# Rescheduling the one-time weight folding between TensorE and VectorE in the first pipeline step

A Trainium2 kernel in raw Bass, reviewed for correctness before it was run.

## The reference

~~~python
import numpy as np
import jax
import jax.numpy as jnp
def _softmax(x, axis=-1):
    return jax.nn.softmax(x, axis=axis)
def _gelu(x):
    return jax.nn.gelu(x, approximate=True)
def _silu(x):
    return jax.nn.silu(x)
def _sigmoid(x):
    return jax.nn.sigmoid(x)
def _layernorm(x, axis=-1, eps=1e-05):
    m = jnp.mean(x, axis=axis, keepdims=True)
    v = jnp.var(x, axis=axis, keepdims=True)
    return (x - m) / jnp.sqrt(v + eps)
def _scatter_add(tgt, idx, src, axis=0):
    return tgt.at[idx].add(src)
def _segment_sum(src, seg, n):
    return jax.ops.segment_sum(src, seg, n)
kernel_name = 'mk_lm_tower_d1_tok_ids1024_r4_56763c'
def setup_inputs(seed: int=0):
    np.random.seed(seed)
    _w = jnp.asarray
    def _rec_inputs():
        import jax
        import jax.numpy as jnp
        _rk = jax.random.key(seed)
        x = jax.random.randint(jax.random.fold_in(_rk, 1), (8, 1024), 0, 199957, jnp.int32)
        return x
    x = _rec_inputs()
    def _L0_tok_setup():
        import jax, jax.numpy as jnp
        import numpy as np
        CUTOFF_ENDS = [0, 12500, 25000, 45000, 50000]
        D_EMBED = 256
        D_PROJ = 256
        DIV_VAL = 4
        N_CLUSTERS = 4
        EMB_SCALE = D_PROJ ** 0.5
        key = jax.random.key(seed)
        ks = jax.random.split(key, 1 + 2 * N_CLUSTERS)
        inp = jax.random.randint(ks[0], (8, 512), 0, CUTOFF_ENDS[-1])
        d = {'inp': inp}
        for i in range(N_CLUSTERS):
            d_i = D_EMBED // DIV_VAL ** i
            size = CUTOFF_ENDS[i + 1] - CUTOFF_ENDS[i]
            d[f'emb{i}'] = jax.random.normal(ks[1 + i], (size, d_i), dtype=jnp.float32) * 0.02
            d[f'proj{i}'] = jax.random.normal(ks[1 + N_CLUSTERS + i], (D_PROJ, d_i), dtype=jnp.float32) * 0.02
        return d
    _L0_tok_all = _L0_tok_setup()
    _L0_tok_in = {k: v for k, v in _L0_tok_all.items() if k in ('emb0', 'emb1', 'emb2', 'emb3', 'proj0', 'proj1', 'proj2', 'proj3')}
    del _L0_tok_all
    def _L0_attn_setup():
        import jax, jax.numpy as jnp
        import numpy as np
        import math
        D = 256
        CHUNK = 64
        B = 4
        S = 1024
        def _layernorm(x, g, b, eps=1e-05):
            mu = jnp.mean(x, axis=-1, keepdims=True)
            var = jnp.mean((x - mu) ** 2, axis=-1, keepdims=True)
            return (x - mu) * jax.lax.rsqrt(var + eps) * g + b
        key = jax.random.key(seed)
        ks = jax.random.split(key, 8)
        lin = lambda k: jax.random.normal(k, (D, D), jnp.float32) * 0.02
        return {'x': jax.random.normal(ks[0], (B, S, D), jnp.float32), 'Wk': lin(ks[1]), 'bk': jnp.zeros((D,), jnp.float32), 'Wv': lin(ks[2]), 'bv': jnp.zeros((D,), jnp.float32), 'Wq': lin(ks[3]), 'bq': jnp.zeros((D,), jnp.float32), 'Wkp': lin(ks[4]), 'bkp': jnp.zeros((D,), jnp.float32), 'Wqp': lin(ks[5]), 'bqp': jnp.zeros((D,), jnp.float32), 'phase_scale': jnp.ones((D,), jnp.float32) * math.pi, 'ln_g': jnp.ones((D,), jnp.float32), 'ln_b': jnp.zeros((D,), jnp.float32), 'Wo': lin(ks[6]), 'bo': jnp.zeros((D,), jnp.float32)}
    _L0_attn_all = _L0_attn_setup()
    _L0_attn_in = {k: v for k, v in _L0_attn_all.items() if k in ('Wk', 'bk', 'Wv', 'bv', 'Wq', 'bq', 'Wkp', 'bkp', 'Wqp', 'bqp', 'phase_scale', 'ln_g', 'ln_b', 'Wo', 'bo')}
    del _L0_attn_all
    def _L0_ffn_setup():
        import jax, jax.numpy as jnp
        import numpy as np
        LN_EPS = 1e-05
        def layer_norm(x, g, b):
            mu = jnp.mean(x, axis=-1, keepdims=True)
            var = jnp.var(x, axis=-1, keepdims=True)
            return (x - mu) / jnp.sqrt(var + LN_EPS) * g + b
        def balanced_assignment(scores):
            T, E = scores.shape
            C = T // E
            taken = jnp.zeros((T,), dtype=bool)
            parts = []
            for e in range(E):
                s = jnp.where(taken, -jnp.inf, scores[:, e])
                _, idx = jax.lax.top_k(s, C)
                parts.append(idx)
                taken = taken.at[idx].set(True)
            return jnp.concatenate(parts)
        key = jax.random.key(seed)
        ks = jax.random.split(key, 4)
        B, S, D, F, E = (4, 512, 256, 1024, 8)
        return {'x': jax.random.normal(ks[0], (B, S, D), dtype=jnp.float32), 'centroids': jax.random.normal(ks[1], (E, D), dtype=jnp.float32) * 0.1, 'ln_g': jnp.ones((D,), dtype=jnp.float32), 'ln_b': jnp.zeros((D,), dtype=jnp.float32), 'w1': jax.random.normal(ks[2], (E, D, F), dtype=jnp.float32) * 0.02, 'b1': jnp.zeros((E, F), dtype=jnp.float32), 'w2': jax.random.normal(ks[3], (E, F, D), dtype=jnp.float32) * 0.02, 'b2': jnp.zeros((E, D), dtype=jnp.float32)}
    _L0_ffn_all = _L0_ffn_setup()
    _L0_ffn_in = {k: v for k, v in _L0_ffn_all.items() if k in ('centroids', 'ln_g', 'ln_b', 'w1', 'b1', 'w2', 'b2')}
    del _L0_ffn_all
    return {'x': x, 'L0_tok_emb0': _L0_tok_in['emb0'], 'L0_tok_emb1': _L0_tok_in['emb1'], 'L0_tok_emb2': _L0_tok_in['emb2'], 'L0_tok_emb3': _L0_tok_in['emb3'], 'L0_tok_proj0': _L0_tok_in['proj0'], 'L0_tok_proj1': _L0_tok_in['proj1'], 'L0_tok_proj2': _L0_tok_in['proj2'], 'L0_tok_proj3': _L0_tok_in['proj3'], 'L0_attn_Wk': _L0_attn_in['Wk'], 'L0_attn_bk': _L0_attn_in['bk'], 'L0_attn_Wv': _L0_attn_in['Wv'], 'L0_attn_bv': _L0_attn_in['bv'], 'L0_attn_Wq': _L0_attn_in['Wq'], 'L0_attn_bq': _L0_attn_in['bq'], 'L0_attn_Wkp': _L0_attn_in['Wkp'], 'L0_attn_bkp': _L0_attn_in['bkp'], 'L0_attn_Wqp': _L0_attn_in['Wqp'], 'L0_attn_bqp': _L0_attn_in['bqp'], 'L0_attn_phase_scale': _L0_attn_in['phase_scale'], 'L0_attn_ln_g': _L0_attn_in['ln_g'], 'L0_attn_ln_b': _L0_attn_in['ln_b'], 'L0_attn_Wo': _L0_attn_in['Wo'], 'L0_attn_bo': _L0_attn_in['bo'], 'L0_ffn_centroids': _L0_ffn_in['centroids'], 'L0_ffn_ln_g': _L0_ffn_in['ln_g'], 'L0_ffn_ln_b': _L0_ffn_in['ln_b'], 'L0_ffn_w1': _L0_ffn_in['w1'], 'L0_ffn_b1': _L0_ffn_in['b1'], 'L0_ffn_w2': _L0_ffn_in['w2'], 'L0_ffn_b2': _L0_ffn_in['b2']}
def reference(x, L0_tok_emb0, L0_tok_emb1, L0_tok_emb2, L0_tok_emb3, L0_tok_proj0, L0_tok_proj1, L0_tok_proj2, L0_tok_proj3, L0_attn_Wk, L0_attn_bk, L0_attn_Wv, L0_attn_bv, L0_attn_Wq, L0_attn_bq, L0_attn_Wkp, L0_attn_bkp, L0_attn_Wqp, L0_attn_bqp, L0_attn_phase_scale, L0_attn_ln_g, L0_attn_ln_b, L0_attn_Wo, L0_attn_bo, L0_ffn_centroids, L0_ffn_ln_g, L0_ffn_ln_b, L0_ffn_w1, L0_ffn_b1, L0_ffn_w2, L0_ffn_b2):
    import jax
    import jax.numpy as jnp
    def _L0_tok_ref(inp, emb0, emb1, emb2, emb3, proj0, proj1, proj2, proj3):
        import jax, jax.numpy as jnp
        import numpy as np
        CUTOFF_ENDS = [0, 12500, 25000, 45000, 50000]
        D_EMBED = 256
        D_PROJ = 256
        DIV_VAL = 4
        N_CLUSTERS = 4
        EMB_SCALE = D_PROJ ** 0.5
        tables = [emb0, emb1, emb2, emb3]
        projs = [proj0, proj1, proj2, proj3]
        flat = inp.reshape(-1)
        out = jnp.zeros((flat.shape[0], D_PROJ), dtype=jnp.float32)
        for i in range(N_CLUSTERS):
            l_idx, r_idx = (CUTOFF_ENDS[i], CUTOFF_ENDS[i + 1])
            mask = (flat >= l_idx) & (flat < r_idx)
            idx = jnp.clip(flat - l_idx, 0, r_idx - l_idx - 1)
            e = jnp.einsum('nd,pd->np', tables[i][idx], projs[i])
            out = jnp.where(mask[:, None], e, out)
        out = out.reshape(*inp.shape, D_PROJ) * jnp.float32(EMB_SCALE)
        return out
    def _L0_attn_ref(x, Wk, bk, Wv, bv, Wq, bq, Wkp, bkp, Wqp, bqp, phase_scale, ln_g, ln_b, Wo, bo):
        import jax, jax.numpy as jnp
        import numpy as np
        import math
        D = 256
        CHUNK = 64
        B = 4
        S = 1024
        def _layernorm(x, g, b, eps=1e-05):
            mu = jnp.mean(x, axis=-1, keepdims=True)
            var = jnp.mean((x - mu) ** 2, axis=-1, keepdims=True)
            return (x - mu) * jax.lax.rsqrt(var + eps) * g + b
        batch, seq_len, dim = x.shape
        key = jnp.einsum('bsd,ed->bse', x, Wk) + bk
        value = jnp.einsum('bsd,ed->bse', x, Wv) + bv
        query = jnp.einsum('bsd,ed->bse', x, Wq) + bq
        key_phase = jnp.tanh(jnp.einsum('bsd,ed->bse', key, Wkp) + bkp) * phase_scale
        query_phase = jnp.tanh(jnp.einsum('bsd,ed->bse', query, Wqp) + bqp) * phase_scale
        bound_real = value * jnp.cos(key_phase)
        bound_imag = value * jnp.sin(key_phase)
        pad_len = -seq_len % CHUNK
        if pad_len > 0:
            pad = ((0, 0), (0, pad_len), (0, 0))
            bound_real = jnp.pad(bound_real, pad)
            bound_imag = jnp.pad(bound_imag, pad)
            query_phase = jnp.pad(query_phase, pad)
        padded_len = seq_len + pad_len
        nc = padded_len // CHUNK
        br = bound_real.reshape(batch, nc, CHUNK, dim)
        bi = bound_imag.reshape(batch, nc, CHUNK, dim)
        qp = query_phase.reshape(batch, nc, CHUNK, dim)
        mem_real = jnp.cumsum(br, axis=2)
        mem_imag = jnp.cumsum(bi, axis=2)
        retrieved = mem_real * jnp.cos(qp) + mem_imag * jnp.sin(qp)
        retrieved = retrieved.reshape(batch, padded_len, dim)[:, :seq_len]
        retrieved = retrieved / math.sqrt(dim)
        out = jnp.einsum('bsd,ed->bse', _layernorm(retrieved, ln_g, ln_b), Wo) + bo
        return x + out
    def _L0_ffn_ref(x, centroids, ln_g, ln_b, w1, b1, w2, b2):
        import jax, jax.numpy as jnp
        import numpy as np
        LN_EPS = 1e-05
        def layer_norm(x, g, b):
            mu = jnp.mean(x, axis=-1, keepdims=True)
            var = jnp.var(x, axis=-1, keepdims=True)
            return (x - mu) / jnp.sqrt(var + LN_EPS) * g + b
        def balanced_assignment(scores):
            T, E = scores.shape
            C = T // E
            taken = jnp.zeros((T,), dtype=bool)
            parts = []
            for e in range(E):
                s = jnp.where(taken, -jnp.inf, scores[:, e])
                _, idx = jax.lax.top_k(s, C)
                parts.append(idx)
                taken = taken.at[idx].set(True)
            return jnp.concatenate(parts)
        D = x.shape[-1]
        feat = x.reshape(-1, D)
        T = feat.shape[0]
        E = centroids.shape[0]
        C = T // E
        norm = layer_norm(feat, ln_g, ln_b)
        scores = jax.lax.stop_gradient(norm @ centroids.T)
        sort_by_expert = balanced_assignment(scores)
        routed = feat[sort_by_expert].reshape(E, C, D)
        h = layer_norm(routed, ln_g, ln_b)
        h = jax.nn.gelu(jnp.einsum('ecd,edf->ecf', h, w1) + b1[:, None, :])
        h = jnp.einsum('ecf,efd->ecd', h, w2) + b2[:, None, :]
        out = routed + h
        inv = jnp.zeros((T,), dtype=jnp.int32).at[sort_by_expert].set(jnp.arange(T, dtype=jnp.int32))
        return out.reshape(T, D)[inv].reshape(x.shape)
    h = _L0_tok_ref(x, L0_tok_emb0, L0_tok_emb1, L0_tok_emb2, L0_tok_emb3, L0_tok_proj0, L0_tok_proj1, L0_tok_proj2, L0_tok_proj3)
    h = h + _L0_attn_ref(_layernorm(h, axis=-1), L0_attn_Wk, L0_attn_bk, L0_attn_Wv, L0_attn_bv, L0_attn_Wq, L0_attn_bq, L0_attn_Wkp, L0_attn_bkp, L0_attn_Wqp, L0_attn_bqp, L0_attn_phase_scale, L0_attn_ln_g, L0_attn_ln_b, L0_attn_Wo, L0_attn_bo)
    h = h + _L0_ffn_ref(_layernorm(h, axis=-1), L0_ffn_centroids, L0_ffn_ln_g, L0_ffn_ln_b, L0_ffn_w1, L0_ffn_b1, L0_ffn_w2, L0_ffn_b2)
    return h
_drawn_inputs = setup_inputs
def setup_inputs(seed=0):
    import zlib
    import numpy as np
    out = dict(_drawn_inputs(seed))
    spreads = {'L0_attn_bk': (0.0, 0.1),
     'L0_attn_bv': (0.0, 0.1),
     'L0_attn_bq': (0.0, 0.1),
     'L0_attn_bkp': (0.0, 0.1),
     'L0_attn_bqp': (0.0, 0.1),
     'L0_attn_phase_scale': (3.1415927410125732, 0.2),
     'L0_attn_ln_g': (1.0, 0.2),
     'L0_attn_ln_b': (0.0, 0.1),
     'L0_attn_bo': (0.0, 0.1),
     'L0_ffn_ln_g': (1.0, 0.2),
     'L0_ffn_ln_b': (0.0, 0.8),
     'L0_ffn_b1': (0.0, 0.337),
     'L0_ffn_b2': (0.0, 0.1)}
    factors = {}
    for name, (base, spread) in spreads.items():
        noise = np.random.default_rng([zlib.crc32(name.encode()), seed]).standard_normal(out[name].shape)
        drawn = base * np.exp(spread * noise) if base else spread * noise
        out[name] = jnp.asarray(drawn.astype(out[name].dtype))
    for name, factor in factors.items():
        out[name] = (out[name] * factor).astype(out[name].dtype)
    return out
~~~

## The kernel before

This version passed the check below.

Parts that the change does not touch are left out, as marked.

~~~python
from collections import namedtuple
from contextlib import ExitStack
import math
import concourse.bass as bass
from concourse import mybir
F32 = mybir.dt.float32
BF16 = mybir.dt.bfloat16
I32 = mybir.dt.int32
F32R = mybir.dt.float32r
U32 = mybir.dt.uint32
ALU = mybir.AluOpType
ACT = mybir.ActivationFunctionType
AX = mybir.AxisListType
P = 128
D = 256
KC = D // P
SUBS = 4
MT = SUBS * P
CHUNK = 64
EPS = 1e-5
ROW = D + 4
STEPS = 11
BIG = -3.0e38
Macro = namedtuple("Macro", "n half b")
def tower(nc, t):
    T = t["tok"].shape[0] * t["tok"].shape[1]
    NT = T // P
    NM = T // MT
    V, W = t["table"].shape
    E, _, F = t["w1"].shape
    C = T // E
    FC = F // P
    CT_ = C // P
    WCH = [(a, min(P, W - a)) for a in range(0, W, P)]
    assert C % MT == 0 and C // MT == 2 and W <= 3 * P
    h1_rows = nc.dram_tensor("h1_rows", (T, ROW), F32, kind="Internal").ap()
    ctx = ExitStack()
    with ctx:
        def sb(name, shape, dt=F32):
            return ctx.enter_context(nc.sbuf_tensor(name, shape, dt))
        def sem(name):
            return ctx.enter_context(nc.semaphore(name))
        banks = [ctx.enter_context(nc.psum_tensor(f"bank{i}", [P, 512], F32)) for i in range(8)]
# ... lines 44 to 62 left out
        BK, BV, BQ, BKP, BQP, PS, LG, LB, FG, FB = range(10)
# ... lines 64 to 122 left out
        def sba(name, shape, dt=F32):
            return phase.enter_context(nc.sbuf_tensor(name, shape, dt))
# ... lines 125 to 128 left out
        wk, wq, wkpT, wqpT, woT, gwo = (raw[:, n * KC * D:(n + 1) * KC * D].rearrange("p (k n) -> p k n", k=KC)
                                        for n in range(6))
        whi = sba("whi", [P, 3, KC, D], F32R)
        wlo = sba("wlo", [P, 3, KC, D], F32R)
        wv = sba("wv", [P, KC, D])
        wout = sba("wout", [P, KC, D])
        lnb_bc = sba("lnb_bc", [P, KC, P])
# ... lines 136 to 158 left out
        onehot = sb("onehot", [P, P, NT], BF16)
        names = """tok_loaded proj_loaded wts_loaded consts vec_loaded prep_dve prep_pe row_ready cur_ready
            eT_psum eT_ready h0_psum h0_stats h0_meanvar h0_steps h0_scales xhat_ready r0_ready r1_ready
            xT_psum xhi_ready xlo_ready kqv_psum tanh_done turn_whole turn_frac turn_abs sin_ready cos_ready
# ... lines 163 to 168 left out
        S = namedtuple("Sems", names)(*[sem(n) for n in names])
# ... lines 170 to 175 left out
        SCALED = len(WCH)
        OPERANDS = SCALED + 1 + 2 * KC
        FOLDED = OPERANDS + 3 * KC + 1 + 6 * KC
        constants = [0]
        def pipeline(eng, step):
            def at(n, half, b):
                return Macro(n, half, b)
            def static(u):
                return Macro(u, u // 2, u % 2) if 0 <= u < NM else None
            for u in range(4):
                step(static(u), static(u - 1), static(u - 2), static(u - 3), static(u + 1))
# ... lines 187 to 200 left out
        def wait_after(eng, s, v):
            if not isinstance(v, int) or v > 0:
                eng.wait_ge(s, v)
        @block.sync
        def _(sp):
# ... lines 206 to 208 left out
            for dst, name in ((wk, "wk"), (wq, "wq"), (wkpT, "wkpT"), (wqpT, "wqpT"), (woT, "woT")):
                sp.dma_start(dst[:, :, :], t[name].rearrange("(k p) n -> p k n", p=P)).then_inc(S.wts_loaded, 16)
            sp.dma_start(wv[:, :, :], t["wvT"].rearrange("(k p) n -> p k n", p=P)).then_inc(S.wts_loaded, 16)
            sp.dma_start(centT[:, :, :], t["centT"].rearrange("(k p) n -> p k n", p=P)).then_inc(S.wts_loaded, 16)
            sp.dma_start(bo_bc[:, :], t["bo"].partition_broadcast(P)).then_inc(S.wts_loaded, 16)
# ... lines 214 to 235 left out
        def _(pl):
# ... lines 237 to 266 left out
            def gather_rows(m):
                if isinstance(m.n, int):
                    src = row_of[:, m.n * SUBS:m.n * SUBS + SUBS]
                else:
                    src = row_of[:, bass.ds(m.n * SUBS, SUBS)]
                wait_after(pl, S.eT_psum, SUBS * (m.n - 1))
                if not isinstance(m.n, int) or m.n >= 2:
                    pl.wait_ge(e_rows[m.b], 16 * SUBS * m.half)
                if not isinstance(m.n, int) or m.n >= 1:
                    pl.wait_ge(e_rows[1 - m.b], 16 * SUBS * (m.half + m.b))
                pl.tensor_copy(cur[:, :], src).then_inc(S.cur_ready, 1)
# ... lines 278 to 308 left out
            def row_scalars(m):
# ... lines 310 to 322 left out
                link(pl.tensor_tensor(nm, mean, minus1[:, :], ALU.mult))
                if not isinstance(m.n, int) or m.n >= 2:
                    pl.wait_ge(h_stored[m.b], 16 * m.half)
                link(pl.tensor_tensor(out[0], rs, rs2, ALU.mult))
# ... lines 327 to 333 left out
            def step(embed, memory, mix, route, gather):
                if memory:
                    if isinstance(memory.n, int) and memory.n == 0:
                        pl.wait_ge(S.prep_dve, FOLDED)
                    add_crow(memory, 0)
# ... lines 339 to 365 left out
            def low_w1(e, b, c):
                pl.wait_ge(S.w1hi_ready, 2 * e + c + 1)
                pl.tensor_tensor(w1lo[:, b, c, :], w1s[:, b, c, :], w1hi[:, b, c, :], ALU.subtract
                                 ).then_inc(S.w1lo_ready, 1)
            low_w1(0, 0, 0)
# ... lines 371 to 388 left out
        def _(ac):
# ... lines 390 to 424 left out
            def sincos(m, kq):
                if kq == 0:
                    wait_after(ac, S.bound_ready, 4 * m.n)
                else:
                    wait_after(ac, S.retrieved, m.n)
                ac.wait_ge(S.turn_frac, 4 * m.n + 2 * kq + 2)
# ... lines 431 to 493 left out
            def evac_nbT(k, first):
                for c in range(KC):
                    ac.wait_ge(S.nbT_psum, 2 * k + c + 1)
                    if c == 0 and not first:
                        ac.wait_ge(S.nlo_ready, 2 * k)
                    ac.activation(nbT[:, c, :], banks[5 + c][:, :], ACT.Identity, scale=vecs[:, FG, c:c + 1],
                                  bias=vecs[:, FB, c:c + 1]).then_inc(S.nbT_ready, 1)
                for c in range(KC):
                    ac.wait_ge(S.nbT_ready, 2 * k + c + 1)
                    if c == 0 and not first:
                        ac.wait_ge(S.mm1_psum, FC * k)
                    ac.activation(nhi[:, c, :], nbT[:, c, :], ACT.Copy).then_inc(S.nhi_ready, 1)
# ... lines 506 to 513 left out
            evac_nbT(0, True)
            def expert(e, half, b, more, more2):
                gelus(2 * e, b)
                if more:
                    round_w1(half + b, 1 - b, 0)
                normalise(2 * e + 1, 1, e)
                evac_nbT(2 * e + 1, False)
                gelus(2 * e + 1, b)
                if more:
                    round_w1(half + b, 1 - b, 1)
                    normalise(2 * e + 2, 0, e + 1)
                    evac_nbT(2 * e + 2, False)
            experts(ac, expert)
        @block.vector
        def _(ve):
            pc = [0]
            def prep(ins):
                pc[0] += 1
                ins.then_inc(S.prep_dve, 1)
                ve.wait_ge(S.prep_dve, pc[0])
            ve.wait_ge(S.tok_loaded, 16)
            rows = V - 1
            def rl(ins, n):
                ins.then_inc(S.row_ready, 1)
                ve.wait_ge(S.row_ready, n)
            rl(ve.tensor_scalar(tokf[:, :], tok[:, :], float(-rows), None, ALU.add), 1)
            rl(ve.tensor_scalar(tokm[:, :], tokf[:, :], float(-rows), None, ALU.is_ge), 2)
            rl(ve.scalar_tensor_tensor(tokm[:, :], tokf[:, :], 0.0, tokm[:, :], ALU.is_lt, ALU.mult), 3)
            ve.tensor_tensor(tokf[:, :], tokf[:, :], tokm[:, :], ALU.mult).then_inc(S.sel_init, 1)
            ve.wait_ge(S.sel_init, 1)
            rl(ve.tensor_scalar(row_of[:, :], tokf[:, :], float(rows), None, ALU.add), 4)
            def scale_projection():
                ve.wait_ge(S.proj_loaded, 16 * len(WCH))
                for k, (a, n) in enumerate(WCH):
                    prep(ve.tensor_scalar(proj[0:n, k, :], proj[0:n, k, :], math.sqrt(D), None, ALU.mult))
            def prepare_operands():
                ve.wait_ge(S.wts_loaded, 16 * 8)
                ve.wait_ge(S.vec_loaded, 16)
                ve.wait_ge(S.consts, constants[0])
                prep(ve.tensor_scalar(turns_of[:, :], vecs[:, PS, :], 1.0 / (2 * math.pi), None, ALU.mult))
                for k in range(KC):
                    prep(ve.tensor_scalar(gwo[:, k, :], woT[:, k, :], vecs[:, LG, k:k + 1], None, ALU.mult))
                    prep(ve.tensor_scalar(lnb_bc[:, k, :], ones[:, :], vecs[:, LB, k:k + 1], None, ALU.mult))
            def save_folded():
                ve.wait_ge(S.prep_pe, 4)
                for n in range(3):
                    for k in range(KC):
                        w = wv[:, k, :] if n == 2 else banks[4 + n][:, k * D:(k + 1) * D]
                        prep(ve.tensor_copy(whi[:, n, k, :], w))
                        prep(ve.tensor_tensor(wlo[:, n, k, :], w, whi[:, n, k, :], ALU.subtract))
                for n in range(2):
                    for k in range(KC):
                        prep(ve.tensor_tensor(fbias[:, n, k:k + 1], banks[6][:, 2 * n + k:2 * n + k + 1],
                                              vecs[:, BKP + n, k:k + 1], ALU.add))
                for k in range(KC):
                    prep(ve.tensor_tensor(wout[:, k, :], gwo[:, k, :], banks[3][:, 0:D], ALU.subtract))
                prep(ve.tensor_tensor(crow[:, :], bo_bc[:, :], banks[3][:, D:2 * D], ALU.add))
            def search_constants():
                prep(ve.tensor_copy(iota_b[:, :], iota_i[:, :]))
                prep(ve.tensor_copy(part_f[:, :], part_i[:, :]))
                prep(ve.tensor_copy(tile_f[:, :], iota_i[:, 0:NT]))
                prep(ve.tensor_copy(digits_f[:, :], digits_i[:, :]))
                for v in range(1, STEPS):
                    prep(ve.tensor_scalar(steps[:, v, :], digits_f[:, 0:7], float(1 << (30 - 3 * v)), None, ALU.mult))
                for n, bits in enumerate((1 << 30, 0, 1 << 30)):
                    if n != 1:
                        prep(ve.tensor_scalar(flips[:, n:n + 1], digits_f[:, 0:1], float(bits), None, ALU.mult))
                prep(ve.tensor_scalar(flips[:, 1:2].bitcast(I32), digits_f[:, 0:1], -float(1 << 30), None, ALU.mult))
                prep(ve.tensor_scalar(flips[:, 1:2].bitcast(I32), flips[:, 1:2].bitcast(I32), (1 << 31) - 1, None,
                                      ALU.bitwise_xor))
            def stats(m, subs, psum_sem, stat_sem, mv_sem, src, st, mv):
                for s in subs:
                    if s % 2 == 0:
                        ve.wait_ge(psum_sem, SUBS * m.n + s + 2)
                    ve.bn_stats(st[:, s, :], src(s)).then_inc(stat_sem, 1)
                ve.wait_ge(stat_sem, SUBS * m.n + subs[-1] + 1)
                ve.sem_inc(S.dve_go, 1)
                for s in subs:
                    ve.bn_aggr(mv[:, s, :], st[:, s, :]).then_inc(mv_sem, 1)
            def pair_of(bank, s):
                return banks[bank][:, (s % 2) * D:(s % 2 + 1) * D]
            def embed_stats(m, pair):
                stats(m, [2 * pair, 2 * pair + 1], S.h0_psum, S.h0_stats, S.h0_meanvar,
                      lambda s: pair_of(2, s), st_e, mv_e)
            def low_xT(m):
                for k in range(KC):
                    ve.wait_ge(S.xhi_ready, 2 * m.n + k + 1)
                    ve.tensor_tensor(xlo[:, k, :], banks[3 + k][:, :], xhi[:, k, :], ALU.subtract
                                     ).then_inc(S.xlo_ready, 1)
            def phase_turns(m, kq):
                for c in range(KC):
                    a = slice(c * MT, (c + 1) * MT)
                    n = 2 * kq + c
# ... lines 607 to 610 left out
                if kq == 0:
                    wait_after(ve, S.sin_ready, 2 * m.n - 1)
                else:
                    wait_after(ve, S.sin_ready, 2 * m.n)
                for c in range(KC):
# ... lines 616 to 618 left out
                    ve.scalar_tensor_tensor(frac[:, kq, a], tanh_[:, kq, a], turns_of[:, c:c + 1], turns[:, a],
                                            ALU.mult, ALU.subtract).then_inc(S.turn_frac, 1)
                ve.wait_ge(S.turn_frac, 4 * m.n + 2 * kq + 2)
                wait_after(ve, S.cos_ready, 2 * m.n + kq)
# ... lines 623 to 639 left out
                wait_after(ve, S.retrieved, m.n)
                ve.wait_ge(S.mem_ready, 2 * m.n + 2)
                ve.wait_ge(S.cos_ready, 2 * m.n + 2)
                ve.tensor_tensor(part[:, 0, :], mem[:, 0, :], cos_[:, 1, :], ALU.mult).then_inc(S.mr_cos, 1)
            def retrieve(m):
                ve.wait_ge(S.mr_cos, m.n + 1)
                ve.wait_ge(S.mi_sin, m.n + 1)
                if not isinstance(m.n, int) or m.n >= 2:
                    ve.wait_ge(S.wo_psum, SUBS * (m.n - 1))
                ve.tensor_tensor(ret[:, m.b, :, :].rearrange("p k m -> p (k m)"), part[:, 0, :], part[:, 1, :], ALU.add
                                 ).then_inc(S.retrieved, 1)
            def retrieved_stats(m):
                stats(m, list(range(SUBS)), S.rT_psum, S.r_stats, S.r_meanvar,
                      lambda s: pair_of(s // 2, s), st_r, mv_r)
            def mix_residual(m, pair):
                ve.wait_ge(S.r_scale, m.n + 1)
                ve.wait_ge(S.r1_ready, SUBS * m.n + 2 * pair + 2)
                if not isinstance(m.n, int) or m.n >= 2:
                    ve.wait_ge(h_stored[m.b], 16 * m.half)
                ve.wait_ge(S.wo_psum, SUBS * m.n + 2 * pair + 2)
                for s in (2 * pair, 2 * pair + 1):
                    ve.scalar_tensor_tensor(hrow[:, m.b, s, 0:D], pair_of(5 + 2 * (s // 2), s), sc_r[:, 1, s:s + 1],
                                            r1[:, m.b, s, :], ALU.mult, ALU.add).then_inc(S.h1_ready, 1)
                stats(m, [2 * pair, 2 * pair + 1], S.h1_ready, S.h1_stats, S.h1_meanvar,
                      lambda s: hrow[:, m.b, s, 0:D], st_h, mv_h)
            def save_scores(m):
                ve.wait_ge(S.scores_psum, m.n + 1)
                dst = scores[:, :, m.n * SUBS:m.n * SUBS + SUBS] if isinstance(m.n, int) else \
                    scores[:, :, bass.ds(m.n * SUBS, SUBS)]
                ve.tensor_copy(dst, banks[6][:, 0:SUBS * E].rearrange("p (s e) -> p e s", e=E)
                               ).then_inc(S.scores_saved, 1)
            def step(embed, memory, mix, route, gather):
                if mix:
                    retrieve(mix)
                if memory:
                    phase_turns(memory, 0)
                if embed and not memory:
                    prepare_operands()
                if embed:
                    embed_stats(embed, 0)
                if memory:
                    phase_turns(memory, 1)
                if embed and not memory:
                    save_folded()
                if memory:
                    bind(memory)
                if mix:
                    retrieved_stats(mix)
                if embed:
                    embed_stats(embed, 1)
                if memory:
                    sum_chunks(memory)
                if mix:
                    mix_residual(mix, 0)
                if memory:
                    real_part(memory)
                if route:
                    save_scores(route)
                if embed:
                    low_xT(embed)
                if mix:
                    mix_residual(mix, 1)
                if memory and not embed:
                    search_constants()
            scale_projection()
            pipeline(ve, step)
            def begin_search(q):
                ve.wait_ge(S.taken_ready, q) if not isinstance(q, int) or q else ve.wait_ge(S.scores_saved, NM)
                src = scores[:, q, :] if isinstance(q, int) else scores[:, bass.ds(q, 1), :].rearrange("p a n -> p (a n)")
                ve.scalar_tensor_tensor(masked[:, :], taken[:, :], BIG, src, ALU.mult, ALU.add
                                        ).then_inc(S.masked_ready, 1)
                ve.wait_ge(S.masked_ready, q + 1)
            def count_above(q, v):
                n = 3 if v == 0 else 7
                if v:
                    ve.tensor_scalar(cand[:, :], steps[:, v, :], thr[:, 0:1], None, ALU.bitwise_xor
                                     ).then_inc(S.cand_ready, 1)
                    ve.wait_ge(S.cand_ready, (STEPS - 1) * q + v)
                c = first[:, :] if v == 0 else cand[:, :].bitcast(F32)
                ve.tensor_tensor(above[:, 0:n, :], masked[:, :].unsqueeze(1).broadcast_to([P, n, NT]),
                                 c.unsqueeze(2).broadcast_to([P, n, NT]), ALU.is_ge).then_inc(S.above_ready, 1)
                ve.wait_ge(S.above_ready, STEPS * q + v + 1)
                with nc.allow_low_precision(reason="counts up to NT are exact in bfloat16"):
                    ve.tensor_reduce(cnt[:, 0:n], above[:, 0:n, :], AX.X, ALU.add).then_inc(S.cnt_ready, 1)
            def take_digit(q, v):
                ve.wait_ge(S.cnt_psum, STEPS * q + v + 1)
                if v == 0:
                    ve.tensor_scalar(inc[:, :].bitcast(I32), banks[7][:, 0:3], C - 0.5, -1.0, ALU.is_ge, ALU.mult
                                     ).then_inc(S.thr_first, 1)
                    ve.wait_ge(S.thr_first, 3 * q + 1)
                    ve.tensor_tensor(inc[:, :], inc[:, :], flips[:, :], ALU.bitwise_and).then_inc(S.thr_first, 1)
                    ve.wait_ge(S.thr_first, 3 * q + 2)
                    ve.scalar_tensor_tensor(thr[:, :].bitcast(I32), inc[:, 0:1].bitcast(I32), -1,
                                            inc[:, 1:2].bitcast(I32), ALU.bitwise_xor,
                                            ALU.bitwise_xor).then_inc(S.thr_first, 1)
                    ve.wait_ge(S.thr_first, 3 * q + 3)
                    ve.tensor_tensor(thr[:, :], thr[:, :], inc[:, 2:3], ALU.bitwise_xor).then_inc(S.thr_ready, 1)
                else:
                    ve.tensor_scalar(flag[:, :], banks[7][:, 0:7], C - 0.5, None, ALU.is_ge, ALU.add,
                                     accum_out=digit[:, 0:1]).then_inc(S.flag_ready, 1)
# ... lines 740 to 745 left out
            def mark(q):
                T_ = thr[:, 0:1].bitcast(F32)
# ... lines 748 to 778 left out
            def write_list(q, b):
                ve.wait_ge(S.list_psum, q + 1)
                ve.tensor_copy(listf[:, :], banks[7][:, 64:64 + 2 * CT_]).then_inc(S.listf_ready, 1)
                ve.wait_ge(S.listf_ready, q + 1)
                if not isinstance(q, int) or q >= 2:
                    for x in range(2):
                        ve.wait_ge(o_stored[x], 16 * SUBS * (q - 1))
# ... lines 786 to 792 left out
            def low_nbT(k):
                for c in range(KC):
                    ve.wait_ge(S.nhi_ready, 2 * k + c + 1)
                    ve.tensor_tensor(nlo[:, c, :], nbT[:, c, :], nhi[:, c, :], ALU.subtract
                                     ).then_inc(S.nlo_ready, 1)
            def finish(k, kb, half, s):
                ve.wait_ge(S.mm2_psum, SUBS * k + s + 1)
                if s == 0:
                    ve.wait_ge(S.resb_ready, SUBS * (k + 1))
                    if not isinstance(half, int) or half >= 1:
                        ve.wait_ge(o_stored[kb], 16 * SUBS * half)
                ve.scalar_tensor_tensor(orow[:, kb, s, :], banks[2 + s % 3][:, 0:D], grow[:, kb, s, D + 3:D + 4],
                                        resb[:, kb, s, :], ALU.add, ALU.add).then_inc(S.final_done, 1)
            def next_round(q, v):
                take_digit(q, v)
                if v < STEPS - 1:
                    count_above(q, v + 1)
                else:
                    mark(q)
            def begin(q):
# ... lines 813 to 826 left out
            def expert(e, half, b, more, more2):
                q, k = e + 1, 2 * e
                if more:
                    next_round(q, 4)
                    next_round(q, 5)
                prepare_sum(k, 0, b)
                if more:
                    next_round(q, 6)
                    next_round(q, 7)
                for s in range(SUBS):
                    if more and s < 3:
                        next_round(q, 8 + s)
                    finish(k, 0, e, s)
                    if s == 0:
                        prepare_sum(k + 1, 1, b)
                    if s == 1:
                        low_nbT(k + 1)
                if more:
                    place_tokens(q)
                    write_list(q, 1 - b)
                    if more2:
                        begin(q + 1)
                    wload(ve, half, b)
                for s in range(SUBS):
                    if more2:
                        next_round(q + 1, s)
                    finish(k + 1, 1, e, s)
                    if more and s == 2:
                        low_nbT(k + 2)
            def wload(eng, half, b):
                eng.wait_ge(w_loaded[1 - b], 64 * (half + 1 + b))
            experts(ve, expert)
        @block.tensor
        def _(pe):
            mm = pe.matmul
            def fold_weights():
                pe.wait_ge(S.prep_dve, OPERANDS)
                for n, (wa, wpT, bias) in enumerate(((wk, wkpT, BK), (wq, wqpT, BQ))):
                    for k in range(KC):
                        for c in range(KC):
                            x = mm(banks[4 + n][:, k * D:(k + 1) * D], wa[:, c, k * P:(k + 1) * P], wpT[:, c, :],
                                   start=(c == 0), stop=(c == KC - 1))
                    for k in range(KC):
                        for c in range(KC):
                            x = mm(banks[6][:, 2 * n + k:2 * n + k + 1], wpT[:, c, k * P:(k + 1) * P],
                                   vecs[:, bias, c:c + 1], start=(c == 0), stop=(c == KC - 1))
                    if n == 1:
                        x.then_inc(S.prep_pe, 2)
                for c in range(KC):
                    x = mm(banks[3][:, 0:D], mean_w[:, :], gwo[:, c, :], start=(c == 0), stop=(c == KC - 1))
                for c in range(KC):
                    x = mm(banks[3][:, D:2 * D], lnb_bc[:, c, :], woT[:, c, :], start=(c == 0), stop=(c == KC - 1))
                x.then_inc(S.prep_pe, 2)
            def embed_T(m, s):
                if s == 0:
                    pe.wait_ge(e_rows[m.b], 16 * SUBS * (m.half + 1))
                wait_after(pe, S.eT_ready, SUBS * m.n + s - 1)
                for k, (a, n) in enumerate(WCH):
                    x = pe.transpose(banks[s % 2][0:n, k * P:(k + 1) * P], erow[:, m.b, s, a:a + n], ident[:, :])
                x.then_inc(S.eT_psum, 1)
            def embed_project(m, s):
                pe.wait_ge(S.eT_ready, SUBS * m.n + s + 1)
                if s % 2 == 0:
                    wait_after(pe, S.r0_ready, 2 * m.n + s // 2)
                for k, (a, n) in enumerate(WCH):
                    x = mm(banks[2][:, (s % 2) * D:(s % 2 + 1) * D], eT[0:n, s % 2, k * P:(k + 1) * P], proj[0:n, k, :],
                           start=(k == 0), stop=(k == len(WCH) - 1))
                x.then_inc(S.h0_psum, 1)
            def turn(dst_bank, src, k):
                for s in range(SUBS):
                    x = pe.transpose(banks[dst_bank][:, s * P:(s + 1) * P], src[:, s, k * P:(k + 1) * P], ident[:, :])
                return x
            def memory_T(m):
                pe.wait_ge(S.xhat_ready, SUBS * (m.n + 1))
                for k in range(KC):
                    wait_after(pe, S.bound_ready, 4 * m.n - 2 + 2 * k)
                    turn(3 + k, xhat[:, m.b], k).then_inc(S.xT_psum, 1)
            def project_kqv(m, w):
                for c in range(KC):
                    n = 2 * w + c
                    bank = (5, 3, 4, 5, 3, 4)[n]
                    if n == 0:
                        pe.wait_ge(S.xhi_ready, 2 * m.n + 2)
                    if n == 0:
                        wait_after(pe, S.tanh_done, 4 * m.n)
                        wait_after(pe, S.h1_ready, SUBS * (m.n - 2) + 2)
                    if n >= 3:
                        pe.wait_ge(S.tanh_done, 4 * m.n + n - 2)
                    for wts, rows in ((whi, xhi), (wlo, xhi), (whi, xlo)):
                        if n == 0 and rows is xlo:
                            pe.wait_ge(S.xlo_ready, 2 * m.n + 2)
                        for k in range(KC):
                            x = mm(banks[bank][:, :], wts[:, w, k, c * P:(c + 1) * P], rows[:, k, :],
                                   start=(wts is whi and rows is xhi and k == 0), stop=(rows is xlo and k == KC - 1))
                    x.then_inc(S.kqv_psum, 1)
            def retrieved_T(m, embed):
                pe.wait_ge(S.retrieved, m.n + 1)
                for s in range(SUBS):
                    if s % 2 == 0 and embed:
                        pe.wait_ge(S.eT_ready, SUBS * embed.n + 3 + s // 2)
                    for k in range(KC):
                        x = pe.transpose(banks[s // 2][:, (s % 2) * D + k * P:(s % 2) * D + (k + 1) * P],
                                         ret[:, m.b, k, s * P:(s + 1) * P], ident[:, :])
                    x.then_inc(S.rT_psum, 1)
            def mix_out(m, pair):
                if pair == 1:
                    pe.wait_ge(S.r_stats, SUBS * (m.n + 1))
                for s in (2 * pair, 2 * pair + 1):
                    for k in range(KC):
                        x = mm(banks[5 + 2 * pair][:, (s % 2) * D:(s % 2 + 1) * D], ret[:, m.b, k, s * P:(s + 1) * P],
                               wout[:, k, :], start=(k == 0), stop=(k == KC - 1))
                    x.then_inc(S.wo_psum, 1)
            def mix_T(m):
                pe.wait_ge(S.nhat_ready, SUBS * (m.n + 1))
                wait_after(pe, S.scores_saved, m.n)
                for k in range(KC):
                    turn(6 + k, nhat, k).then_inc(S.nT_psum, 1)
            def route_scores(m):
                pe.wait_ge(S.nT_ready, 2 * m.n + 2)
                for k in range(KC):
                    x = mm(banks[6][0:E, :], centT[:, k, :], nT[:, k, :], start=(k == 0), stop=(k == KC - 1))
                x.then_inc(S.scoreT_psum, 1)
            def route_T(m):
                pe.wait_ge(S.scoreT_ready, m.n + 1)
                pe.sem_inc(S.pe_go, 1)
                for s in range(SUBS):
                    x = pe.transpose(banks[6][:, s * E:(s + 1) * E], scoreT[:, s * P:(s + 1) * P], ident[0:E, 0:E])
                x.then_inc(S.scores_psum, 1)
            def step(embed, memory, mix, route, gather):
                if memory:
                    if isinstance(memory.n, int) and memory.n == 0:
                        pe.wait_ge(S.prep_dve, FOLDED)
                    memory_T(memory)
                if embed:
                    embed_T(embed, 0)
                    embed_T(embed, 1)
                if memory:
                    project_kqv(memory, 0)
                if embed:
                    embed_project(embed, 0)
                    embed_project(embed, 1)
                if embed and not memory:
                    fold_weights()
                if memory:
                    project_kqv(memory, 1)
                if embed:
                    embed_T(embed, 2)
                    embed_T(embed, 3)
                if memory:
                    project_kqv(memory, 2)
                if mix:
                    retrieved_T(mix, embed)
                if embed:
                    embed_project(embed, 2)
                    embed_project(embed, 3)
                if route:
                    mix_T(route)
                if mix:
                    mix_out(mix, 0)
                if route:
                    route_scores(route)
                if mix:
                    mix_out(mix, 1)
                if route:
                    route_T(route)
            pe.wait_ge(S.consts, constants[0])
            pe.wait_ge(S.prep_dve, SCALED)
            pipeline(pe, step)
            def count_round(q, v):
                n = 3 if v == 0 else 7
                pe.wait_ge(S.cnt_ready, STEPS * q + v + 1)
                mm(banks[7][:, 0:n], ones16[:, :], cnt[:, 0:n], start=True, stop=True).then_inc(S.cnt_psum, 1)
            def rank_round(q):
                pe.wait_ge(S.gteq_ready, 2 * q + 2)
                g = gteq[:, :, :].rearrange("p g n -> p (g n)")
                mm(banks[7][:, 128:128 + 2 * NT], later16[:, :], g, start=True, stop=True)
                mm(banks[7][:, 128 + 2 * NT:128 + 4 * NT], ones16[:, :], g, start=True, stop=True
                   ).then_inc(S.rank_psum, 1)
            def list_round(q):
                pe.wait_ge(S.onehot_ready, q + 1)
                for j in range(NT):
                    x = mm(banks[7][:, 64:64 + 2 * CT_], onehot[:, :, j], tokhot[:, j, :],
                           start=(j == 0), stop=(j == NT - 1))
                x.then_inc(S.list_psum, 1)
            def ffn_T(k, kb):
                pe.wait_ge(S.nb_ready, SUBS * (k + 1))
                wait_after(pe, S.nbT_ready, 2 * k)
                for c in range(KC):
                    turn(5 + c, nb, c).then_inc(S.nbT_psum, 1)
            def up(k, b, f):
                n = FC * k + f
                if f == 0:
                    pe.wait_ge(S.nhi_ready, 2 * k + 2)
                wait_after(pe, S.gelu_done, n - 1)
                for w, rows in ((w1hi, nhi), (w1lo, nhi), (w1hi, nlo)):
                    if f == 0 and rows is nlo:
                        pe.wait_ge(S.nlo_ready, 2 * k + 2)
                    for c in range(KC):
                        x = mm(banks[f % 2][:, :], w[:, b, c, f * P:(f + 1) * P], rows[:, c, :],
                               start=(w is w1hi and rows is nhi and c == 0), stop=(rows is nlo and c == KC - 1))
                x.then_inc(S.mm1_psum, 1)
            def down(k, kb, b, s):
# ... lines 1029 to 1032 left out
                for f in range(FC):
                    if s == 0 and f >= FC - 2:
                        pe.wait_ge(S.gelu_done, FC * k + f + 1)
                    x = mm(banks[2 + s % 3][:, 0:D], hT[:, f, s * P:(s + 1) * P],
# ... lines 1037 to 1047 left out
            def expert(e, half, b, more, more2):
# ... lines 1049 to 1051 left out
                for f in range(FC):
                    up(k, b, f)
                    if more and f % 2:
                        count_round(q, 4 + f // 2)
                for s in range(SUBS):
                    down(k, 0, b, s)
                    if s == 1:
                        ffn_T(k + 1, 1)
                    if more and s < 3:
                        count_round(q, 8 + s)
                if more:
                    rank_round(q)
                for f in range(FC):
                    up(k + 1, b, f)
                    if more and f == 7:
                        list_round(q)
                for s in range(SUBS):
                    down(k + 1, 1, b, s)
                    if more and s == 2:
                        ffn_T(k + 2, 0)
                    if more2:
# ... lines 1073 to 1078 left out
def kernel(**inputs):
# ... lines 1080 to 1086 left out
    T = x.size
# ... lines 1088 to 1113 left out
    t = {n: nc.dram_tensor(f"in_{n}", v.shape, mybir.dt.from_np(v.dtype), kind="ExternalInput").ap()
         for n, v in a.items()}
    t["out"] = nc.dram_tensor("out_rows", (T, D), F32, kind="ExternalOutput").ap()
# ... lines 1117 to 1120 left out
~~~

## The change

The folding of the key and query phase weights runs once, in the first pipeline step. This version spreads it out so that it holds up the embedding stage less. The value weights need no fold and are split into high and low parts as soon as they are loaded. The key weights are split once the key fold signals, and the query weights, biases, output weights and constant row follow after the second pair of embedding statistics. TensorE issues the transposes of sub-tiles 2 and 3 before the fold, and it signals `prep_pe` once per stage.

~~~diff
--- before.py
+++ after.py
@@ -553,15 +553,19 @@
                 prep(ve.tensor_scalar(turns_of[:, :], vecs[:, PS, :], 1.0 / (2 * math.pi), None, ALU.mult))
                 for k in range(KC):
                     prep(ve.tensor_scalar(gwo[:, k, :], woT[:, k, :], vecs[:, LG, k:k + 1], None, ALU.mult))
                     prep(ve.tensor_scalar(lnb_bc[:, k, :], ones[:, :], vecs[:, LB, k:k + 1], None, ALU.mult))
+                split_weights(2, lambda k: wv[:, k, :])
+            def split_weights(n, source):
+                for k in range(KC):
+                    prep(ve.tensor_copy(whi[:, n, k, :], source(k)))
+                    prep(ve.tensor_tensor(wlo[:, n, k, :], source(k), whi[:, n, k, :], ALU.subtract))
+            def save_keys():
+                ve.wait_ge(S.prep_pe, 1)
+                split_weights(0, lambda k: banks[4][:, k * D:(k + 1) * D])
             def save_folded():
-                ve.wait_ge(S.prep_pe, 4)
-                for n in range(3):
-                    for k in range(KC):
-                        w = wv[:, k, :] if n == 2 else banks[4 + n][:, k * D:(k + 1) * D]
-                        prep(ve.tensor_copy(whi[:, n, k, :], w))
-                        prep(ve.tensor_tensor(wlo[:, n, k, :], w, whi[:, n, k, :], ALU.subtract))
+                ve.wait_ge(S.prep_pe, 3)
+                split_weights(1, lambda k: banks[5][:, k * D:(k + 1) * D])
                 for n in range(2):
                     for k in range(KC):
                         prep(ve.tensor_tensor(fbias[:, n, k:k + 1], banks[6][:, 2 * n + k:2 * n + k + 1],
                                               vecs[:, BKP + n, k:k + 1], ALU.add))
@@ -679,15 +683,17 @@
                     embed_stats(embed, 0)
                 if memory:
                     phase_turns(memory, 1)
                 if embed and not memory:
-                    save_folded()
+                    save_keys()
                 if memory:
                     bind(memory)
                 if mix:
                     retrieved_stats(mix)
                 if embed:
                     embed_stats(embed, 1)
+                if embed and not memory:
+                    save_folded()
                 if memory:
                     sum_chunks(memory)
                 if mix:
                     mix_residual(mix, 0)
@@ -869,15 +875,14 @@
                     for k in range(KC):
                         for c in range(KC):
                             x = mm(banks[6][:, 2 * n + k:2 * n + k + 1], wpT[:, c, k * P:(k + 1) * P],
                                    vecs[:, bias, c:c + 1], start=(c == 0), stop=(c == KC - 1))
-                    if n == 1:
-                        x.then_inc(S.prep_pe, 2)
+                    x.then_inc(S.prep_pe, 1)
                 for c in range(KC):
                     x = mm(banks[3][:, 0:D], mean_w[:, :], gwo[:, c, :], start=(c == 0), stop=(c == KC - 1))
                 for c in range(KC):
                     x = mm(banks[3][:, D:2 * D], lnb_bc[:, c, :], woT[:, c, :], start=(c == 0), stop=(c == KC - 1))
-                x.then_inc(S.prep_pe, 2)
+                x.then_inc(S.prep_pe, 1)
             def embed_T(m, s):
                 if s == 0:
                     pe.wait_ge(e_rows[m.b], 16 * SUBS * (m.half + 1))
                 wait_after(pe, S.eT_ready, SUBS * m.n + s - 1)
@@ -964,15 +969,15 @@
                     project_kqv(memory, 0)
                 if embed:
                     embed_project(embed, 0)
                     embed_project(embed, 1)
-                if embed and not memory:
-                    fold_weights()
                 if memory:
                     project_kqv(memory, 1)
                 if embed:
                     embed_T(embed, 2)
                     embed_T(embed, 3)
+                if embed and not memory:
+                    fold_weights()
                 if memory:
                     project_kqv(memory, 2)
                 if mix:
                     retrieved_T(mix, embed)
~~~

## The check

The check is the build for the chip, then a run in the instruction-level simulator with its race detector on. The run must end, and the outputs must be finite and agree with the reference within bounds. The ways it can end:

A. it passes
B. a data race: two accesses to the same memory (SBUF, PSUM or DRAM) that nothing orders, a PSUM bank conflict among them
C. a semaphore race: a wait that different increments can meet, or an increment or clear that is not ordered with a wait and can change what the wait sees
D. deadlock or hang: instructions wait on each other for ever, whether the build finds the cycle, the simulator stops, or the run times out
E. NaN or inf turns up in an output or on the way
F. wrong values: finite, but they differ from the reference by more than the check allows
G. a read of memory that was never written or still holds another tile's data, or an access out of bounds
H. the build refuses the kernel: no space, an operand or instruction that the hardware rules do not allow, or a check of the builder such as low-precision accumulation
I. the chip stops the program with an error

## The review, before the run

**Where the code runs.** `if embed and not memory` holds only at `u = 0`, because `static(-1)` is None and every later embed step has a memory macro. The moved code is therefore traced once, outside any runtime loop, and the Python counter `pc` stays valid.

**`prep_dve` counts (KC = 2).**
- `scale_projection` gives SCALED. The first part of `prepare_operands` adds 1 + 2·KC = 5, which is exactly OPERANDS, and the new `split_weights(2, ...)` comes after that point.
- PE's `wait_ge(S.prep_dve, OPERANDS)` therefore still covers `turns_of`, `gwo` and `lnb_bc`.
- After OPERANDS come three splits of 4, four `fbias` writes, two `wout` writes and one `crow`, 19 in all. FOLDED − OPERANDS = 3·2 + 1 + 6·2 = 19.
- PE and Pool thus wait for the true last prep instruction. `search_constants` follows later, with its total unchanged.

**`prep_pe` counts.** There is one increment after n=0, one after n=1 and one after the bank 3 products, so 3 in total. The waits are 1 in `save_keys` and 3 in `save_folded`. PE is the only incrementer, and matmuls complete in program order (the Trainium skill, "TensorE: Matmul & The Clock Gate"). Level 1 therefore means bank 4 is finished, and level 3 means banks 3, 5 and 6 are finished. A leftover wait for 4 elsewhere would hang, but the visible code has none.

**PSUM banks.** `save_keys` reads bank 4 while PE may write 5, 6, 3 and then 2, so they share no bank. Banks 5, 6 and 3 are read only after the third increment. The next writes to banks 3 and 4 are in `memory_T` of step 1, behind `pe.wait_ge(S.prep_dve, FOLDED)`. Accumulation groups within banks 3 to 6 still run one after another, each with `start=(c == 0)`.

**Deadlock, worked through step 0.**
- PE now runs embed_T 0,1; embed_project 0,1; embed_T 2,3; fold; embed_project 2,3.
- embed_T 2 and 3 wait for `eT_ready` 1 and 2, which embed_project 0 and 1 already needed, so nothing new blocks the fold.
- The fold needs OPERANDS, which VectorE reaches using only loads and constants.
- VectorE's first statistics need `h0_psum` 2, produced before the fold. `save_keys` needs fold stage n=0.
- The second statistics need `h0_psum` 4. That needs the fold, `eT_ready` 3 and 4, and `r0_ready` 1, which follows from the first statistics.
- `save_folded` then needs only work PE has already issued. No cycle appears.
- Pool's FOLDED wait belongs to step 1, after its step 0 work on the second pair.

**Transpose buffers.** embed_T 2 overwrites bank 0 after `eT_ready` 1, and embed_T 3 overwrites bank 1 after `eT_ready` 2. The third `eT_psum` increment still comes after embed_project 0 in PE order, so refilling `eT` slot 0 is as well ordered as before.

**SBUF.** `wts_loaded` at 128 counts all eight loads, `wv` among them, before its early split. `whi` and `wlo` are read by PE only after FOLDED. Each split is a copy, a wait, then a subtract, because every `prep` waits on its own increment. `fbias` reaches ScalarE through `kqv_psum`, which lies behind FOLDED on PE. `crow` has its own FOLDED wait on Pool.

**Least trusted place.** `raw` holds `wk` through `gwo`, and its declaration is among the omitted lines, so it may share storage with pipeline buffers. `gwo` now lives past the second statistics pair. A buffer filled from those statistics in step 0 that overlaps `raw` would race. The visible memory-stage writers all follow FOLDED, and buffers filled in step 0 already overlapped the fold through pair 0, so this is improbable.

**Build and numerics.** `split_weights` is defined before it is called. Sources map 0→bank 4, 1→bank 5, 2→`wv`, as before. Each subtract has at most one PSUM input, and dtypes and arithmetic are unchanged.

Chances: A 93%, B 2.5%, C 1%, D 1.5%, E 0.3%, F 0.7%, G 0.3%, H 0.5%, I 0.2%.

Forecast: A

## The result

The version passed the check.

## Which parts matter

Each of these was run through the same check:

- the change without its part at lines 873 to 874 (from `if n == 1:`) of the kernel before: passed the check
- the change without its part at lines 879 to 879 (from `x.then_inc(S.prep_pe, 2)`) of the kernel before: passed the check

## Why

The change moves work within step 0 and renumbers one semaphore. Four places could have broken, and the code closes each.

**`prep_pe` levels.** `x.then_inc(S.prep_pe, 1)` sits after each of the two trips over `n`, and a third follows the bank 3 products. `save_keys` waits for 1 and `save_folded` waits for 3. PE is the only incrementer in the printed code, and every increment is on a matmul, so level 1 follows the last bank 4 product and level 3 follows the last bank 3 product.

The two runs with a part left out show that other increments pass too; in neither is a threshold crossed earlier than in the change.
- With `if n == 1: x.then_inc(S.prep_pe, 2)` restored, the level goes 0, 2, 3. The wait for 1 is met later than in the change, after both folds. That version passed.
- With the last increment restored to 2, the level goes 1, 2, 4. The wait for 3 is still met only by the last increment. That version passed.

The wait for 3 is not the only thing that orders the bank 3 reads. `save_folded` stands after the second statistics pair, which waits for `h0_psum` 4 from `embed_project` 3, and PE runs that after the fold, so even a wait for 2 would leave those reads behind the bank 3 products (not run). One small slip would break the count, also not run. A wait left at 4, with three increments of 1, would never be met. VectorE would then stop in step 0. PE would finish step 0 and stop at `pe.wait_ge(S.prep_dve, FOLDED)` at the head of its step 1, waiting for increments that come after VectorE's wait.

**`prep_dve` levels.** PE starts the fold at OPERANDS = SCALED + 1 + 2·KC, which is SCALED + 5. The new `split_weights(2, lambda k: wv[:, k, :])` is placed after the loop that writes `gwo` and `lnb_bc`, so the fifth increment is still the last `lnb_bc` write. Placed before that loop, its four increments would meet OPERANDS with `gwo` and `lnb_bc` unwritten (not run). The remaining instructions number 4 + 4 + 4 + 4 + 2 + 1 = 19, which equals FOLDED − OPERANDS, so FOLDED still means that `crow` is written.

**PSUM banks under the new overlap.** `save_keys` now reads bank 4 while PE may be writing banks 5, 6, 3 or 2. The key bias columns 0 and 1 of bank 6 are also finished at level 1, but the second trip then writes columns 2 and 3 of that same bank. The change leaves all the `fbias` reads in `save_folded`, after level 3. Reading the key bias in `save_keys` could have put VectorE and PE on bank 6 at once (not run).

**Order of waits in step 0.** In PE order the fold now follows `embed_T` 2 and 3, which wait for `eT_ready` 1 and 2. `embed_project` 0 and 1 stand earlier and already wait for those values, so the fold gains no new dependency. In VectorE order `save_keys` precedes the second statistics pair, which waits for `h0_psum` 4 from `embed_project` 3, after the fold on PE. The fold's own wait is for OPERANDS, which VectorE reached before its first statistics pair. No cycle forms.

The passing run also reports no race on the storage behind `raw`. The printed code does not show what shares it, so the reason there rests on the run alone. No run measures whether the new order is faster, and the move of `fold_weights` and the VectorE split were not tested separately.

## On a chip

The overlap that `save_keys` creates has VectorE reading bank 4 while PE writes other banks, which the PSUM page of the Trainium skill reports as clean on trn2; the same page asks for the increment on the producing matmul, and the code has it on a later matmul of the same stage, which completes after the bank 4 products in program order. The simulator pass leaves open whether the reordering saves time on a chip, and nothing shown measures that.

## The review in hindsight

The forecast of A was right. The deciding steps were the two counts: "3·2 + 1 + 6·2 = 19" for FOLDED − OPERANDS, and the three `prep_pe` levels set against the waits for 1 and 3. The walk through step 0 closed the deadlock suspicion by showing that the fold waits for OPERANDS and otherwise stands behind `eT_ready` values that PE already needed earlier.

One step was thinner than it could have been. "`save_keys` reads bank 4 while PE may write 5, 6, 3 and then 2, so they share no bank" is correct. It does not say that bank 6 is a bank where a further early read could have collided, since both trips over `n` write it. The doubt about `raw` could not be closed from the printed lines, and it was weighed sensibly against the fact that step 0 buffers already overlapped the fold.

## What to carry to other kernels

When one completion signal is split into several, list the semaphore level after each producing stage and check that no threshold is crossed before the stage whose data is read next, and that every threshold is reached. Look also for another wait that already orders the same read. Exact increments can vary, as both runs with a part left out show, so compare the crossings and not the increments alone. When extra instructions join a counted sequence, check on which side of each intermediate threshold they fall, as well as the total. For every read that is moved earlier, name the PSUM banks the other engine may still be writing at that time.
